# A change to a kernel

A Trainium2 kernel in raw Bass. Each change is traced through the code before it is run; then its result is given, and at the end why.

## The inputs

From the reference program:

~~~python
kernel_name = 'mk_conv_preact_d1_conv_nchw256_r4_00f009'
_drawn_inputs = setup_inputs
def setup_inputs(seed: int=0):
    np.random.seed(seed)
    _w = jnp.asarray
    def _rec_inputs():
        import jax
        import jax.numpy as jnp
        _gk = jax.random.key(seed)
        x = -0.0002091 + 1 * jax.random.normal(jax.random.fold_in(_gk, 1), (32, 64, 56, 56), jnp.float32)
        return x
    x = _rec_inputs()
    def _L0_conv_setup():
        import jax, jax.numpy as jnp
        import numpy as np
        BOUND = 1.0
        key = jax.random.key(seed)
        kx, kw = jax.random.split(key)
        x = jax.random.normal(kx, (32, 64, 56, 56), dtype=jnp.float32)
        fan_in = 64 * 3 * 3
        fan_out = 64 * 3 * 3
        std = 2.0 * np.sqrt(2.0 / (fan_in + fan_out))
        W = jax.random.normal(kw, (64, 64, 3, 3), dtype=jnp.float32) * std
        return {'x': x, 'W': W}
    _L0_conv_all = _L0_conv_setup()
    _L0_conv_in = {k: v for k, v in _L0_conv_all.items() if k in ('W',)}
    del _L0_conv_all
    return {'x': x, 'L0_conv_W': _L0_conv_in['W']}
def setup_inputs(seed=0):
    import zlib
    import numpy as np
    out = dict(_drawn_inputs(seed))
    spreads = {}
    factors = {}
    for name, (base, spread) in spreads.items():
        noise = np.random.default_rng([zlib.crc32(name.encode()), seed]).standard_normal(out[name].shape)
        drawn = base * np.exp(spread * noise) if base else spread * noise
        out[name] = jnp.asarray(drawn.astype(out[name].dtype))
    for name, factor in factors.items():
        out[name] = (out[name] * factor).astype(out[name].dtype)
    return out
~~~

## The kernel

This version passes the check below. Lines that stand in the diff are not repeated here, as marked.

~~~python
from contextlib import ExitStack
from dataclasses import dataclass
import concourse.bass as bass
from concourse import mybir
F32 = mybir.dt.float32
F16 = mybir.dt.float16
ALU = mybir.AluOpType
ACT = mybir.ActivationFunctionType
GROUPS = 32
EPS = 1e-5
SCALE = 2.0 ** 9
QUARTER = 0.25 / SCALE ** 2
XRING = 8
HRING = 3
NRING = 2
# ... lines 16 to 30 stand in the diff
    assert 2 * C == 128 and CO == C and C // GROUPS == 2 and KH == KW == 3 and H == W == 56 and B % 2 == 0
    assert (C // GROUPS) * H * W * SCALE ** 2 < 65504.0 ** 2
    HW = H * W
    TAPS = KH * KW
    BR = 7
    BN = BR * W
# ... lines 37 to 63 stand in the diff
    SHARED = 8
    PIECES = [(0, 16), (16, 32), (32, 48), (48, 56)]
    NPIECE = len(PIECES)
    with ExitStack() as ctx:
        def sb(name, shape, dt):
            return ctx.enter_context(nc.sbuf_tensor(name, shape, dt))
        def sem(name):
            return ctx.enter_context(nc.semaphore(name))
# ... lines 72 to 78 stand in the diff
        ident = sb("ident", [CO, CO], F16)
        filler = sb("filler", [128, 448], F16)
        stats = sb("stats", [128, 2 * NSTAT, 6], F32)
# ... lines 82 to 88 stand in the diff
        w_loaded = sem("w_loaded")
        w_signed = sem("w_signed")
        ident_step = sem("ident_step")
        filler_ready = sem("filler_ready")
        eps_ready = sem("eps_ready")
        w_turned = sem("w_turned")
        w_ready = sem("w_ready")
        blocks_ready = sem("blocks_ready")
        coef_step = sem("coef_step")
        var_ready = sem("var_ready")
        std_ready = sem("std_ready")
        coef_ready = sem("coef_ready")
        xnorm_early = sem("xnorm_early")
        hi_early = sem("hi_early")
        lo_early = sem("lo_early")
# ... lines 104 to 110 stand in the diff
        add_done = sem("add_done")
        def at(t, a, b):
            return t[:, a * W:b * W]
        def both(t, k):
            return t[2 * k:2 * k + 2].rearrange("b c h w -> (b c) (h w)")
# ... lines 116 to 121 stand in the diff
            a, b = PIECES[n]
            eng.dma_start(at(xbuf[:, k % XRING, :], a, b), at(both(x, k), a, b)).then_inc(loaded[k % XRING][n], 16)
        @block.sync
        def _(sp):
            for k in range(AHEAD):
                for n in range(NPIECE):
                    start_load(sp, k, n)
                if k == 0:
# ... lines 130 to 163 stand in the diff
        def _(pool):
            nc.gpsimd.memset(ident[:], 0.0).then_inc(ident_step, 1)
            pool.wait_ge(ident_step, 1)
            nc.gpsimd.affine_select(out=ident[:], in_=ident[:], compare_op=ALU.not_equal, fill=1.0,
                                    base=0, pattern=[[-1, CO]], channel_multiplier=1).then_inc(ident_step, 1)
            def lo(k, c):
                a, b = chunks(k)[c]
                pool.wait_ge(xnorm_ready, chunks_before(k) + c)
# ... lines 172 to 191 stand in the diff
            nc.scalar.activation(warm[:], eps[:], ACT.Sqrt, bias=eps[:])
            act.wait_ge(w_loaded, 16)
            nc.scalar.sign(w_sign[:], w_raw[:]).then_inc(w_signed, 1)
            def deviation(k):
                act.wait_ge(var_ready, k + 1)
                nc.scalar.activation(std[:], own[:, 1:2], ACT.Sqrt, bias=eps[:], scale=QUARTER).then_inc(std_ready, 1)
            def normalise(k, c):
                a, b = chunks(k)[c]
                s = k % XRING
                nc.scalar.activation(at(xnorm[:, k % NRING, :], a, b), at(xbuf[:, s, :], a, b), ACT.Identity,
                                     bias=coef[:, s, 1:2], scale=coef[:, s, 0:1]).then_inc(xnorm_ready, 1)
            def hi(k, c):
                a, b = chunks(k)[c]
                if (k, c) == (0, 0):
                    b = SHARED
# ... lines 207 to 220 stand in the diff
            act.wait_ge(w_turned, 1)
# ... lines 222 to 231 stand in the diff
                    hi(k, c)
                    if (k, c) == (0, 0):
                        w_copy(1)
# ... lines 235 to 256 stand in the diff
                dve.wait_ge(coef_step, 4 * k + 1)
                nc.vector.bn_aggr(own[:], stats[:]).then_inc(var_ready, 1)
# ... lines 259 to 272 stand in the diff
                dve.wait_ge(coef_ready, 2)
                nc.vector.tensor_scalar(at(halves[:, 0, 0, :], SHARED, b), at(xbuf[:, 0, :], SHARED, b),
                                        coef[:, 0, 0:1], coef[:, 0, 1:2], ALU.mult, ALU.add).then_inc(hi_early, 1)
                nc.vector.tensor_scalar(at(xnorm[:, 0, :], a, b), at(xbuf[:, 0, :], a, b),
                                        coef[:, 0, 0:1], coef[:, 0, 1:2], ALU.mult, ALU.add).then_inc(xnorm_early, 1)
                dve.wait_ge(hi_early, 1)
                dve.wait_ge(hi_ready, 1)
# ... lines 280 to 327 stand in the diff
                for _ in range(rounds):
                    for n, (lanes, cols) in enumerate(((LOW, LOW), (HIGH, HIGH), (LOW, HIGH), (HIGH, LOW))):
                        pe.matmul(psum[cols, 3 + 4 * (n // 2), 0:448], filler[lanes, 0:CO], filler[lanes, :],
                                  start=True, stop=True)
            pe.wait_ge(loaded[0][0], 16)
            pe.wait_ge(filler_ready, 1)
            warm(WARM_UP)
            pe.wait_ge(ident_step, 2)
            pe.wait_ge(w_signed, 1)
            turned = w_sign[:].rearrange("o (c t) -> o t c", t=TAPS)
            for n, ky in enumerate(TAP_ROWS):
                for kx in range(KW):
                    for lanes in (LOW, HIGH):
                        mm = pe.matmul(psum[lanes, n, kx * CO:(kx + 1) * CO],
# ... lines 342 to 385 stand in the diff
    import concourse.bacc as _bacc
    from concourse import mybir as _mybir
    from concourse.bass_utils import run_bass_kernel_spmd as _run
    nc = _bacc.Bacc("TRN2", target_bir_lowering=False, num_devices=1)
    arrays, args = {}, []
    for name in _INS:
        a = _np.ascontiguousarray(inputs[name])
        arrays[f"in_{name}_dram"] = a
        args.append(nc.dram_tensor(f"in_{name}_dram", a.shape, _mybir.dt.from_np(a.dtype), kind="ExternalInput").ap())
    shape = tuple(inputs["x"].shape)
    args.append(nc.dram_tensor("out_0_dram", shape, _mybir.dt.float32, kind="ExternalOutput").ap())
    conv_preact_kernel(nc, *args)
    r = _run(nc, [arrays], core_ids=[0])
    return r.results[0]["out_0_dram"]
~~~

## The check

Each version is built for the chip and then run in the instruction-level simulator with its race detector on. The run must end, and the outputs must be finite and agree with the reference within bounds. A version can fail by a data race, a semaphore race, a deadlock, NaN or inf, wrong values, a read of memory that it has not written, or a refusal by the build. The simulator fills memory that was never written with NaN and refuses most reads of bytes that still belong to an earlier tile. The race detector takes semaphore waits and drains, with what follows from them, as order. Queue order serves between TensorE's matmuls and transposes, except in the row-tile case below; on another engine it does not order a compute instruction's write after an earlier compute instruction's read, whatever the distance. It also counts as data races, when nothing orders them, two engines on one PSUM bank and 32-partition quadrant, reads included; two matmuls from different row tiles of one tiling mode into one bank and quadrant; and two Pool instructions in which different Q7 cores both read or both write the same 16 partitions, the cores being counted from each operand's start partition. A wait on an engine's compute instruction covers its earlier compute instructions. Most reads of SBUF or PSUM bytes last written under another tensor's name are refused, padding included.

## Change 1, to the kernel above

~~~diff
--- before.py
+++ after.py
@@ -16,15 +16,20 @@
 AHEAD = 4
 WARM_UP = 11
 KEEP_WARM = 7
+WINOGRAD = (2, 5, 8, 11, 14)
 LOW, HIGH, ALL = slice(0, 64), slice(64, 128), slice(0, 128)
 @dataclass(frozen=True)
-class Phase:
+class Block:
     pair: int
-    group: int
+    unit: int
+    bank: int
+    away: bool
     first: int
     rows: int
-    home: int
-    away: int
+    product: int | None = None
+    @property
+    def halfway(self):
+        return 9 if self.product is None else 3
 def conv_preact_kernel(nc: bass.Bass, x: bass.AP, w: bass.AP, out: bass.AP):
     B, C, H, W = x.shape
     CO, _, KH, KW = w.shape
@@ -37,27 +42,57 @@
     STAT = 448
     NSTAT = HW // STAT
     NP = B // 2
-    LAST = 2 * NP - 1
-    phases = []
-    for e in range(2 * NP):
-        first = 28 * (e % 2)
-        here = 2 * (e % 2)
-        if e < LAST:
-            cuts = [(first, 7, here), (first + 14, 7, here + 1)]
-        else:
-            cuts = [(first, 7, here), (first + 14, 4, here + 1), (first + 22, 3, (here + 2) % 4)]
-        phases += [Phase(e // 2, e, row, n, bank, 4 + bank) for row, n, bank in cuts]
-    def phases_before(e):
-        return 2 * e + (e > LAST)
-    def by_scalar(e):
-        return e % 2 == 1 and e != LAST
-    def moves_before(e):
-        return sum(by_scalar(i) for i in range(e))
-    def aways_before(e):
-        return sum(not by_scalar(i) for i in range(min(e, LAST)))
+    LAST = NP - 1
+    WROW, WROWS = 25, 18
+    WPAIRS = WROWS // 2
+    WN = WPAIRS * W
+    def home_units(k):
+        if k == LAST:
+            return [[(0, 7), (14, 7)], [(28, 7), (42, 4)], [(50, 3)]]
+        if k in WINOGRAD:
+            return [[(WROW + WROWS, 7), (WROW + WROWS + 7, 6)], [2, 1], [0, 3]]
+        return [[(0, 7), (14, 7)], [(28, 7), (42, 7)]]
+    def away_units(k):
+        if k == LAST:
+            return [[(7, 7), (21, 7)], [(35, 7), (46, 4)], [(53, 3)]]
+        if k in WINOGRAD:
+            return [[(0, 8), (8, 8)], [(16, 9)]]
+        return [[(7, 7), (21, 7)], [(35, 7), (49, 7)]]
+    def home_before(k):
+        return sum(len(home_units(i)) for i in range(k))
+    def away_before(k):
+        return sum(len(away_units(i)) for i in range(k))
+    def home_blocks_before(k, i=0):
+        return (sum(len(u) for j in range(k) for u in home_units(j))
+                + sum(len(u) for u in home_units(k)[:i]) if k < NP else sum(len(u) for j in range(k) for u in home_units(j)))
+    def away_blocks_before(k, i=0):
+        return (sum(len(u) for j in range(k) for u in away_units(j))
+                + sum(len(u) for u in away_units(k)[:i]) if k < NP else sum(len(u) for j in range(k) for u in away_units(j)))
+    def blocks_of(k, away):
+        out = []
+        for i, unit in enumerate(away_units(k) if away else home_units(k)):
+            u = (away_before(k) if away else home_before(k)) + i
+            for j, what in enumerate(unit):
+                bank = 2 * (u % 2) + j + (4 if away else 0)
+                if isinstance(what, int):
+                    out.append(Block(k, u, bank, away, WROW, WROWS, what))
+                else:
+                    out.append(Block(k, u, bank, away, *what))
+        return out
+    def by_scalar(k, i):
+        return k != LAST and (i == 1 or k in WINOGRAD)
+    AWAY = [(k, i) for k in range(NP) for i in range(len(away_units(k)))]
+    def moves_before(u):
+        return sum(by_scalar(*AWAY[v]) for v in range(u))
+    def aways_before(u):
+        return sum(0 if by_scalar(k, i) else len(away_units(k)[i]) if k == LAST and i else 1 for k, i in AWAY[:u])
+    def winograd_before(k):
+        return sum(p < k for p in WINOGRAD)
     def chunks(k):
         if k < 2:
             return [(0, 15), (15, 29), (29, 43), (43, 56)]
+        if k in WINOGRAD:
+            return [(0, 26), (42, 56)]
         return [(0, 29), (29, 56)]
     def chunks_before(k):
         return sum(len(chunks(i)) for i in range(k))
@@ -72,7 +107,14 @@
         xbuf = sb("xbuf", [128, XRING, HW], F32)
         xnorm = sb("xnorm", [128, NRING, HW], F32)
         halves = sb("halves", [128, HRING, 2, HW], F16)
-        moved = sb("moved", [128, 2, 2, BN], F32)
+        moved = sb("moved", [128, 2, 2 * 8 * W], F32)
+        lines = sb("lines", [128, 4 * WN], F32)
+        line_halves = sb("line_halves", [128, 2, 4 * WN], F16)
+        sums_norm = sb("sums_norm", [128, WN], F32)
+        turns = sb("turns", [128, 2, WN], F32)
+        crossings = sb("crossings", [128, 2, WN], F32)
+        w_products = sb("w_products", [128, 4, KW, CO], F16)
+        w_outer = sb("w_outer", [128, KW, CO], F16)
         w_raw = sb("w_raw", [CO, C * TAPS], F32)
         w_sign = sb("w_sign", [CO, C * TAPS], F16)
         w_taps = sb("w_taps", [128, KH, KW, CO], F16)
@@ -82,7 +124,7 @@
         own = sb("own", [128, 2], F32)
         var, std, inv, dev, eps, warm = [sb(name, [128, 1], F32)
                                          for name in ("var", "std", "inv", "dev", "eps", "warm")]
-        coef = sb("coef", [128, XRING, 2], F32)
+        coef = sb("coef", [128, XRING, 3], F32)
         psum = ctx.enter_context(nc.psum_tensor("psum", [128, 8, 512], F32))
         loaded = [[sem(f"loaded{s}_{p}") for p in range(NPIECE)] for s in range(XRING)]
         stored = [sem(f"stored{s}") for s in range(XRING)]
@@ -104,7 +146,17 @@
         xnorm_ready = sem("xnorm_ready")
         hi_ready = sem("hi_ready")
         lo_ready = sem("lo_ready")
-        conv_done = sem("conv_done")
+        lines_made = sem("lines_made")
+        line_hi_ready = sem("line_hi_ready")
+        line_lo_ready = sem("line_lo_ready")
+        sums_norm_ready = sem("sums_norm_ready")
+        sums_lo_ready = sem("sums_lo_ready")
+        outer_ready = sem("outer_ready")
+        products_ready = sem("products_ready")
+        turned = sem("turned")
+        crossed = sem("crossed")
+        home_conv = sem("home_conv")
+        away_conv = sem("away_conv")
         home_done = sem("home_done")
         away_done = sem("away_done")
         move_done = sem("move_done")
@@ -116,6 +168,7 @@
         block = ctx.enter_context(nc.Block())
         ORDER = sorted(range(TAPS), key=lambda t: (abs(t // KW - 1), abs(t % KW - 1)))
         TAP_ROWS = [1, 0, 2]
+        DIFF, STEP, SUM = slice(0, 2 * WN), slice(2 * WN, 3 * WN), slice(3 * WN, 4 * WN)
         def landed(k):
             return 16 * (k // XRING + 1)
         def start_load(eng, k, n):
@@ -130,34 +183,51 @@
                     sp.dma_start(w_raw[:], w.rearrange("o c h w -> o (c h w)")).then_inc(w_loaded, 16)
             def store(k, a, b):
                 sp.dma_start(at(both(out, k), a, b), at(xbuf[:, k % XRING, :], a, b)).then_inc(stored[k % XRING], 16)
-            def store_group(e):
-                sp.wait_ge(home_done, e + 1)
-                if by_scalar(e):
-                    sp.wait_ge(add_done, moves_before(e + 1))
+            def wait_away(k, i):
+                u = away_before(k) + i
+                if by_scalar(k, i):
+                    sp.wait_ge(add_done, moves_before(u + 1))
                 else:
-                    sp.wait_ge(away_done, 2 * aways_before(e + 1))
-                first = 28 * (e % 2)
-                store(e // 2, first, first + 14)
-                store(e // 2, first + 14, first + 28)
+                    sp.wait_ge(away_done, 2 * aways_before(u + 1))
+            def store_unit(k, i):
+                if k in WINOGRAD:
+                    if i == 0:
+                        wait_away(k, 0)
+                        store(k, 0, 16)
+                        sp.wait_ge(home_done, home_before(k) + 1)
+                        store(k, WROW + WROWS, H)
+                    else:
+                        wait_away(k, 1)
+                        store(k, 16, WROW)
+                        sp.wait_ge(home_done, home_before(k) + 3)
+                        store(k, WROW, WROW + WROWS)
+                    return
+                sp.wait_ge(home_done, home_before(k) + i + 1)
+                wait_away(k, i)
+                store(k, 28 * i, 28 * i + 14)
+                store(k, 28 * i + 14, 28 * i + 28)
             def load_ahead(k, n):
                 new = k + AHEAD
                 if new < NP:
-                    sp.wait_ge(conv_done, phases_before(2 * k) + n)
+                    if k in WINOGRAD:
+                        sp.wait_ge(away_conv, away_blocks_before(k) + min(n, 3))
+                    else:
+                        sp.wait_ge(away_conv, away_blocks_before(k) + n)
                     start_load(sp, new, n - 1)
             for k in range(NP):
                 if k >= 1:
-                    store_group(2 * k - 1)
+                    store_unit(k - 1, 1)
                 if XRING <= k + AHEAD < NP:
                     sp.wait_ge(stored[(k + AHEAD) % XRING], 64 * ((k + AHEAD) // XRING))
                 load_ahead(k, 1)
                 load_ahead(k, 2)
-                store_group(2 * k)
+                store_unit(k, 0)
                 load_ahead(k, 3)
                 load_ahead(k, 4)
-            for n, p in enumerate(phases[phases_before(LAST):]):
-                sp.wait_ge(home_done, LAST + 1 + n)
-                sp.wait_ge(away_done, 2 * (aways_before(LAST) + 1 + n))
-                store(NP - 1, p.first, p.first + 2 * p.rows)
+            for n, (first, rows) in enumerate(((28, 14), (42, 8), (50, 6))):
+                sp.wait_ge(home_done, home_before(LAST) + 2 + n)
+                sp.wait_ge(away_done, 2 * (aways_before(away_before(LAST) + 1) + 1 + n))
+                store(LAST, first, first + rows)
             for k in range(NP - XRING, NP):
                 sp.wait_ge(stored[k % XRING], 64 * (k // XRING + 1) + (16 if k == NP - 1 else 0))
         @block.gpsimd
@@ -172,20 +242,78 @@
                 pool.wait_ge(hi_ready, chunks_before(k) + c + 1)
                 nc.gpsimd.tensor_tensor(at(halves[:, k % HRING, 1, :], a, b), at(xnorm[:, k % NRING, :], a, b),
                                         at(halves[:, k % HRING, 0, :], a, b), ALU.subtract).then_inc(lo_ready, 1)
-            def add_away(e):
-                k = e // 2
-                m = moves_before(e)
-                first = 28 * (e % 2)
+            def add_away(k, i):
+                u = away_before(k) + i
+                m = moves_before(u)
                 pool.wait_ge(move_done, 2 * (m + 1))
-                away = at(xbuf[:, k % XRING, :], first, first + 28).rearrange("p (n m) -> p n m", m=2 * BN)[:, :, BN:]
-                nc.gpsimd.tensor_tensor(away, away, moved[:, m % 2], ALU.add).then_inc(add_done, 1)
+                slot = xbuf[:, k % XRING, :]
+                if k in WINOGRAD:
+                    first = away_units(k)[i][0][0]
+                    rows = sum(n for _, n in away_units(k)[i])
+                    away, part = at(slot, first, first + rows), moved[:, m % 2, 0:rows * W]
+                else:
+                    away = at(slot, 28 * i, 28 * i + 28).rearrange("p (n m) -> p n m", m=2 * BN)[:, :, BN:]
+                    part = moved[:, m % 2, 0:2 * BN].rearrange("p (n m) -> p n m", m=BN)
+                nc.gpsimd.tensor_tensor(away, away, part, ALU.add).then_inc(add_done, 1)
+            def make_lines(k):
+                s = k % XRING
+                for n in (1, 2):
+                    pool.wait_ge(loaded[s][n], landed(k))
+                if winograd_before(k):
+                    before = WINOGRAD[winograd_before(k) - 1]
+                    pool.wait_ge(home_done, home_before(before) + 2)
+                    pool.wait_ge(line_lo_ready, winograd_before(k))
+                    pool.wait_ge(sums_norm_ready, winograd_before(k))
+                pairs_of_rows = at(xbuf[:, s, :], WROW, WROW + WROWS).rearrange("p (r m) -> p r m", m=2 * W)
+                odd, even = pairs_of_rows[:, :, 0:W], pairs_of_rows[:, :, W:]
+                nc.gpsimd.tensor_tensor(lines[:, STEP].rearrange("p (r w) -> p r w", w=W), even, odd,
+                                        ALU.subtract).then_inc(lines_made, 1)
+                nc.gpsimd.tensor_tensor(lines[:, DIFF], at(xbuf[:, s, :], WROW - 1, WROW + WROWS - 1),
+                                        at(xbuf[:, s, :], WROW + 1, WROW + WROWS + 1), ALU.subtract).then_inc(lines_made, 1)
+                nc.gpsimd.tensor_tensor(lines[:, SUM].rearrange("p (r w) -> p r w", w=W), odd, even,
+                                        ALU.add).then_inc(lines_made, 1)
+            def lo_sums(k):
+                n = winograd_before(k)
+                pool.wait_ge(sums_norm_ready, n + 1)
+                pool.wait_ge(line_hi_ready, 2 * (n + 1))
+                nc.gpsimd.tensor_tensor(line_halves[:, 1, SUM], sums_norm[:], line_halves[:, 0, SUM],
+                                        ALU.subtract).then_inc(sums_lo_ready, 1)
+            def cross(k):
+                n = winograd_before(k)
+                pool.wait_ge(turned, n + 1)
+                pool.wait_ge(home_done, home_before(k) + 2)
+                if n:
+                    pool.wait_ge(home_done, home_before(WINOGRAD[n - 1]) + 3)
+                nc.gpsimd.tensor_tensor(crossings[:, 0], turns[:, 0], turns[:, 1], ALU.add).then_inc(crossed, 1)
+                nc.gpsimd.tensor_tensor(crossings[:, 1], turns[:, 0], turns[:, 1], ALU.subtract).then_inc(crossed, 1)
+            def weights_of_products():
+                pool.wait_ge(w_ready, KH)
+                middle, above, below = (w_taps[:, n] for n in range(KH))
+                nc.gpsimd.tensor_tensor(w_outer[:], above, below, ALU.add).then_inc(outer_ready, 1)
+                nc.gpsimd.tensor_scalar(w_products[:, 0], above, 1.0 / SCALE, 0.0, ALU.mult, ALU.add).then_inc(products_ready, 1)
+                nc.gpsimd.tensor_scalar(w_products[:, 3], below, -1.0 / SCALE, 0.0, ALU.mult, ALU.add).then_inc(products_ready, 1)
+                pool.wait_ge(outer_ready, 1)
+                nc.gpsimd.tensor_tensor(w_products[:, 1], w_outer[:], middle, ALU.add).then_inc(products_ready, 1)
+                nc.gpsimd.tensor_tensor(w_products[:, 2], w_outer[:], middle, ALU.subtract).then_inc(products_ready, 1)
             for k in range(NP):
                 if k >= 2:
-                    add_away(2 * (k - 2) + 1)
+                    if k - 2 in WINOGRAD:
+                        cross(k - 2)
+                    add_away(k - 2, 1)
+                if k in WINOGRAD:
+                    make_lines(k)
                 for c in range(len(chunks(k))):
                     if (k, c) != (0, 0):
                         lo(k, c)
-            add_away(LAST - 2)
+                if k in WINOGRAD:
+                    lo_sums(k)
+                if k - 1 in WINOGRAD:
+                    add_away(k - 1, 0)
+                if k == 1:
+                    weights_of_products()
+            if LAST - 1 in WINOGRAD:
+                cross(LAST - 1)
+            add_away(LAST - 1, 1)
         @block.scalar
         def _(act):
             act.wait_ge(eps_ready, 1)
@@ -207,25 +335,44 @@
                 s = k % XRING
                 nc.scalar.activation(at(halves[:, k % HRING, 0, :], a, b), at(xbuf[:, s, :], a, b), ACT.Identity,
                                      bias=coef[:, s, 1:2], scale=coef[:, s, 0:1]).then_inc(hi_ready, 1)
-            def move_away(e):
-                m = moves_before(e)
-                bank = 4 + 2 * (e % 2)
-                act.wait_ge(conv_done, phases_before(e + 1))
+            def move_away(k, i):
+                u = away_before(k) + i
+                m = moves_before(u)
+                bank = 4 + 2 * (u % 2)
+                act.wait_ge(away_conv, away_blocks_before(k, i + 1))
                 if m >= 2:
                     act.wait_ge(add_done, m - 1)
+                unit = away_units(k)[i]
+                size = unit[0][1] * W
                 for here, there in ((LOW, HIGH), (HIGH, LOW)):
-                    nc.scalar.mul(moved[here, m % 2], psum[there, bank:bank + 2, 0:BN], 1.0 / SCALE).then_inc(move_done, 1)
-            deviation(0)
+                    nc.scalar.mul(moved[here, m % 2, 0:len(unit) * size].rearrange("p (n m) -> p n m", m=size),
+                                  psum[there, bank:bank + len(unit), 0:size], 1.0 / SCALE).then_inc(move_done, 1)
+            def line_upper(k):
+                n = winograd_before(k)
+                s = k % XRING
+                act.wait_ge(lines_made, 3 * n + 2)
+                if n:
+                    act.wait_ge(home_conv, home_blocks_before(WINOGRAD[n - 1], 3))
+                nc.scalar.activation(line_halves[:, 0, 0:3 * WN], lines[:, 0:3 * WN], ACT.Identity,
+                                     scale=coef[:, s, 0:1]).then_inc(line_hi_ready, 1)
+                act.wait_ge(lines_made, 3 * n + 3)
+                nc.scalar.activation(line_halves[:, 0, SUM], lines[:, SUM], ACT.Identity,
+                                     bias=coef[:, s, 2:3], scale=coef[:, s, 0:1]).then_inc(line_hi_ready, 1)
+                if n:
+                    act.wait_ge(sums_lo_ready, n)
+                nc.scalar.activation(sums_norm[:], lines[:, SUM], ACT.Identity,
+                                     bias=coef[:, s, 2:3], scale=coef[:, s, 0:1]).then_inc(sums_norm_ready, 1)
             def w_copy(n):
                 nc.scalar.copy(w_taps[:, n], psum[:, n, 0:KW * CO].rearrange("p (t o) -> p t o", o=CO)).then_inc(w_ready, 1)
             act.wait_ge(w_turned, 1)
             w_copy(0)
             for k in range(NP):
                 if k >= 2:
-                    move_away(2 * (k - 2) + 1)
-                act.wait_ge(coef_ready, 2 * (k + 1))
+                    move_away(k - 2, 1)
+                act.wait_ge(coef_ready, 3 * (k + 1))
                 if k >= HRING:
-                    act.wait_ge(conv_done, phases_before(2 * (k - HRING + 1)))
+                    act.wait_ge(home_conv, home_blocks_before(k - HRING + 1))
+                    act.wait_ge(away_conv, away_blocks_before(k - HRING + 1))
                 if k >= NRING:
                     act.wait_ge(lo_ready, chunks_before(k - NRING + 1) - 1)
                 for c in range(len(chunks(k))):
@@ -235,22 +382,24 @@
                         w_copy(2)
                     else:
                         normalise(k, c)
+                if k in WINOGRAD:
+                    line_upper(k)
                 if k + 1 < NP:
                     deviation(k + 1)
-            move_away(LAST - 2)
+                if k - 1 in WINOGRAD:
+                    move_away(k - 1, 0)
+            move_away(LAST - 1, 1)
         @block.vector
         def _(dve):
             nc.vector.memset(eps[:], EPS * QUARTER).then_inc(eps_ready, 1)
             nc.vector.memset(filler[:], 1.0).then_inc(filler_ready, 1)
-            def pair_stats(k):
+            def pair_stats(k, some):
                 s = k % XRING
-                for n in range(NSTAT):
-                    a, b = n * STAT, (n + 1) * STAT
+                for n in some:
                     if n % 2 == 0:
                         dve.wait_ge(loaded[s][n // 2], landed(k))
-                    nc.vector.bn_stats(stats[:, n, :], xbuf[:, s, a:b]).then_inc(blocks_ready, 1)
-            def coefficients(k):
-                s = k % XRING
+                    nc.vector.bn_stats(stats[:, n, :], xbuf[:, s, n * STAT:(n + 1) * STAT]).then_inc(blocks_ready, 1)
+            def aggregate(k):
                 dve.wait_ge(blocks_ready, NSTAT * (k + 1))
                 nc.vector.stream_shuffle(stats[:, NSTAT:2 * NSTAT, :], stats[:, 0:NSTAT, :],
                                          [i ^ 1 for i in range(32)]).then_inc(coef_step, 1)
@@ -259,14 +408,18 @@
                 dve.wait_ge(var_ready, k + 1)
                 nc.vector.tensor_scalar(var[:], own[:, 1:2], QUARTER, EPS * QUARTER,
                                         ALU.mult, ALU.add).then_inc(coef_step, 1)
+            def scale(k):
+                s = k % XRING
                 dve.wait_ge(std_ready, k + 1)
                 nc.vector.reciprocal(inv[:], std[:]).then_inc(coef_step, 1)
                 dve.wait_ge(coef_step, 4 * k + 3)
                 nc.vector.tensor_scalar(dev[:], var[:], inv[:], std[:], ALU.mult, ALU.add).then_inc(coef_step, 1)
                 dve.wait_ge(coef_step, 4 * k + 4)
                 nc.vector.reciprocal(coef[:, s, 0:1], dev[:]).then_inc(coef_ready, 1)
-                dve.wait_ge(coef_ready, 2 * k + 1)
+                dve.wait_ge(coef_ready, 3 * k + 1)
                 nc.vector.tensor_scalar(coef[:, s, 1:2], own[:, 0:1], -1.0, coef[:, s, 0:1],
+                                        ALU.mult, ALU.mult).then_inc(coef_ready, 1)
+                nc.vector.tensor_scalar(coef[:, s, 2:3], own[:, 0:1], -2.0, coef[:, s, 0:1],
                                         ALU.mult, ALU.mult).then_inc(coef_ready, 1)
             def early_chunk():
                 a, b = chunks(0)[0]
@@ -280,48 +433,99 @@
                 dve.wait_ge(xnorm_early, 1)
                 nc.vector.tensor_tensor(at(halves[:, 0, 1, :], a, b), at(xnorm[:, 0, :], a, b),
                                         at(halves[:, 0, 0, :], a, b), ALU.subtract).then_inc(lo_early, 1)
-            def add_home(e):
-                bank = 2 * (e % 2)
-                dve.wait_ge(conv_done, phases_before(e + 1))
-                first = 28 * (e % 2)
-                rows = at(xbuf[:, e // 2 % XRING, :], first, first + 28).rearrange("p (n m) -> p n m", m=2 * BN)[:, :, 0:BN]
-                nc.vector.scalar_tensor_tensor(rows, psum[:, bank:bank + 2, 0:BN], 1.0 / SCALE, rows,
+            def add_rows(k, bank, first, rows):
+                part = at(xbuf[:, k % XRING, :], first, first + rows)
+                return nc.vector.scalar_tensor_tensor(part, psum[:, bank, 0:rows * W], 1.0 / SCALE, part, ALU.mult, ALU.add)
+            def add_home(k, i):
+                u = home_before(k) + i
+                bank = 2 * (u % 2)
+                dve.wait_ge(home_conv, home_blocks_before(k, i + 1))
+                if k in WINOGRAD:
+                    (first, rows), (second, fewer) = home_units(k)[i]
+                    add_rows(k, bank, first, rows)
+                    add_rows(k, bank + 1, second, fewer).then_inc(home_done, 1)
+                    return
+                both_rows = at(xbuf[:, k % XRING, :], 28 * i, 28 * i + 28).rearrange("p (n m) -> p n m", m=2 * BN)[:, :, 0:BN]
+                nc.vector.scalar_tensor_tensor(both_rows, psum[:, bank:bank + 2, 0:BN], 1.0 / SCALE, both_rows,
                                                ALU.mult, ALU.add).then_inc(home_done, 1)
-            def add_away(e):
-                bank = 4 + 2 * (e % 2)
-                first = 28 * (e % 2)
-                rows = at(xbuf[:, e // 2 % XRING, :], first, first + 28).rearrange("p (n m) -> p n m", m=2 * BN)[:, :, BN:]
+            def add_away(k, i):
+                u = away_before(k) + i
+                bank = 4 + 2 * (u % 2)
+                dve.wait_ge(away_conv, away_blocks_before(k, i + 1))
+                both_rows = at(xbuf[:, k % XRING, :], 28 * i, 28 * i + 28).rearrange("p (n m) -> p n m", m=2 * BN)[:, :, BN:]
                 for here, there in ((LOW, HIGH), (HIGH, LOW)):
-                    nc.vector.scalar_tensor_tensor(rows[here], psum[there, bank:bank + 2, 0:BN], 1.0 / SCALE, rows[here],
-                                                   ALU.mult, ALU.add).then_inc(away_done, 1)
-            def add_phase(p, n):
-                size = p.rows * W
-                dve.wait_ge(conv_done, phases_before(LAST) + n + 1)
-                rows = at(xbuf[:, p.pair % XRING, :], p.first, p.first + p.rows)
-                nc.vector.scalar_tensor_tensor(rows, psum[:, p.home, 0:size], 1.0 / SCALE, rows,
+                    nc.vector.scalar_tensor_tensor(both_rows[here], psum[there, bank:bank + 2, 0:BN], 1.0 / SCALE,
+                                                   both_rows[here], ALU.mult, ALU.add).then_inc(away_done, 1)
+            def add_last(n, home, away):
+                dve.wait_ge(home_conv, home_blocks_before(LAST, 1) + n + 1)
+                add_rows(LAST, home.bank, home.first, home.rows).then_inc(home_done, 1)
+                dve.wait_ge(away_conv, away_blocks_before(LAST, 1) + n + 1)
+                part = at(xbuf[:, LAST % XRING, :], away.first, away.first + away.rows)
+                for here, there in ((LOW, HIGH), (HIGH, LOW)):
+                    nc.vector.scalar_tensor_tensor(part[here], psum[there, away.bank, 0:away.rows * W], 1.0 / SCALE,
+                                                   part[here], ALU.mult, ALU.add).then_inc(away_done, 1)
+            def line_lower(k):
+                n = winograd_before(k)
+                dve.wait_ge(line_hi_ready, 2 * n + 1)
+                if n:
+                    dve.wait_ge(home_conv, home_blocks_before(WINOGRAD[n - 1], 3))
+                nc.vector.scalar_tensor_tensor(line_halves[:, 1, 0:3 * WN], lines[:, 0:3 * WN], coef[:, k % XRING, 0:1],
+                                               line_halves[:, 0, 0:3 * WN], ALU.mult, ALU.subtract).then_inc(line_lo_ready, 1)
+            def turn(k):
+                u = home_before(k) + 1
+                bank = 2 * (u % 2)
+                n = winograd_before(k)
+                if n:
+                    dve.wait_ge(crossed, 2 * n)
+                dve.wait_ge(home_conv, home_blocks_before(k, 1) + 1)
+                dve.wait_ge(lines_made, 3 * (n + 1))
+                nc.vector.scalar_tensor_tensor(turns[:, 1], psum[:, bank, 0:WN], 1.0 / SCALE, lines[:, STEP],
+                                               ALU.mult, ALU.subtract).then_inc(turned, 1)
+                dve.wait_ge(home_conv, home_blocks_before(k, 1) + 2)
+                nc.vector.scalar_tensor_tensor(turns[:, 0], psum[:, bank + 1, 0:WN], 1.0 / SCALE, lines[:, SUM],
                                                ALU.mult, ALU.add).then_inc(home_done, 1)
-                rows = at(xbuf[:, p.pair % XRING, :], p.first + p.rows, p.first + 2 * p.rows)
-                for here, there in ((LOW, HIGH), (HIGH, LOW)):
-                    nc.vector.scalar_tensor_tensor(rows[here], psum[there, p.away, 0:size], 1.0 / SCALE, rows[here],
-                                                   ALU.mult, ALU.add).then_inc(away_done, 1)
+            def finish(k):
+                u = home_before(k) + 2
+                bank = 2 * (u % 2)
+                n = winograd_before(k)
+                pairs_of_rows = at(xbuf[:, k % XRING, :], WROW, WROW + WROWS).rearrange("p (r m) -> p r m", m=2 * W)
+                dve.wait_ge(crossed, 2 * (n + 1))
+                dve.wait_ge(home_conv, home_blocks_before(k, 3))
+                for j in range(2):
+                    row = nc.vector.scalar_tensor_tensor(
+                        pairs_of_rows[:, :, j * W:(j + 1) * W], crossings[:, j].rearrange("p (r w) -> p r w", w=W), 0.5,
+                        psum[:, bank + j, 0:WN].rearrange("p (r w) -> p r w", w=W), ALU.mult, ALU.add)
+                row.then_inc(home_done, 1)
             for k in range(2):
-                pair_stats(k)
-                coefficients(k)
+                pair_stats(k, range(NSTAT))
+                aggregate(k)
+                scale(k)
                 if k == 0:
                     early_chunk()
             for k in range(NP):
-                if k >= 1:
-                    add_home(2 * k - 1)
+                if 1 <= k < NP - 1:
+                    scale(k + 1)
+                if k >= 1 and k - 1 not in WINOGRAD:
+                    add_home(k - 1, 1)
                 if 1 <= k < NP - 2:
-                    pair_stats(k + 2)
-                add_home(2 * k)
-                add_away(2 * k)
+                    pair_stats(k + 2, range(4))
+                if k - 1 in WINOGRAD:
+                    finish(k - 1)
+                if 1 <= k < NP - 2:
+                    pair_stats(k + 2, range(4, NSTAT))
+                add_home(k, 0)
+                if k not in WINOGRAD:
+                    add_away(k, 0)
                 if k == 0:
-                    pair_stats(2)
+                    pair_stats(2, range(NSTAT))
                 if k < NP - 2:
-                    coefficients(k + 2)
-            for n, p in enumerate(phases[phases_before(LAST):]):
-                add_phase(p, n)
+                    aggregate(k + 2)
+                if k + 1 in WINOGRAD:
+                    line_lower(k + 1)
+                if k in WINOGRAD:
+                    turn(k)
+            for n, (home, away) in enumerate(zip(blocks_of(LAST, False)[2:], blocks_of(LAST, True)[2:])):
+                add_last(n, home, away)
         @block.tensor
         def _(pe):
             def warm(rounds):
@@ -342,44 +546,86 @@
                                        turned[:, ky * KW + kx, :], ident[:], start=True, stop=True)
             mm.then_inc(w_turned, 1)
             warm(KEEP_WARM)
-            def wait_lower(k, c):
-                if (k, c) == (0, 0):
+            def wait_bank(b):
+                if b.unit < 2:
+                    return
+                if not b.away:
+                    pe.wait_ge(home_done, b.unit - 1)
+                elif by_scalar(*AWAY[b.unit - 2]):
+                    pe.wait_ge(move_done, 2 * moves_before(b.unit - 1))
+                else:
+                    pe.wait_ge(away_done, 2 * aways_before(b.unit - 1))
+            def last_chunk(b):
+                k = b.pair
+                return next(n for n, (a, z) in enumerate(chunks(k)) if min(b.first + b.rows, H - 1) < z)
+            def wait_upper(b):
+                k = b.pair
+                if b.product is None:
+                    pe.wait_ge(hi_ready, chunks_before(k) + last_chunk(b) + 1)
+                    if (k, last_chunk(b)) == (0, 0):
+                        pe.wait_ge(hi_early, 1)
+                else:
+                    pe.wait_ge(products_ready, 4)
+                    pe.wait_ge(line_hi_ready, 2 * winograd_before(k) + (2 if b.product == 1 else 1))
+            def wait_lower(b):
+                k = b.pair
+                if b.product == 1:
+                    pe.wait_ge(sums_lo_ready, winograd_before(k) + 1)
+                elif b.product is not None:
+                    pe.wait_ge(line_lo_ready, winograd_before(k) + 1)
+                elif (k, last_chunk(b)) == (0, 0):
                     pe.wait_ge(lo_early, 1)
                 else:
-                    pe.wait_ge(lo_ready, chunks_before(k) + c)
-            for p in phases:
-                k, e = p.pair, p.group
-                end = p.first + 2 * p.rows
-                c = next(n for n, (a, b) in enumerate(chunks(k)) if min(end, H - 1) < b)
-                tiles = [(LOW, LOW, p.first, p.home), (HIGH, HIGH, p.first, p.home),
-                         (LOW, HIGH, p.first + p.rows, p.away), (HIGH, LOW, p.first + p.rows, p.away)]
-                for half in range(2):
-                    if half == 0:
-                        pe.wait_ge(hi_ready, chunks_before(k) + c + 1)
-                        if (k, c) == (0, 0):
-                            pe.wait_ge(hi_early, 1)
-                        old = e - 1 if p.home // 2 != e % 2 else e - 2
-                        if old >= 0:
-                            pe.wait_ge(home_done, old + 1)
-                            if by_scalar(old):
-                                pe.wait_ge(move_done, 2 * moves_before(old + 1))
-                            else:
-                                pe.wait_ge(away_done, 2 * aways_before(old + 1))
+                    pe.wait_ge(lo_ready, chunks_before(k) + last_chunk(b))
+            def step(b, n):
+                half, m = divmod(n, b.halfway)
+                if n == 0:
+                    wait_bank(b)
+                    wait_upper(b)
+                    if b == blocks_of(0, False)[0]:
+                        pe.wait_ge(w_ready, 1)
+                if (n, b) == (KW, blocks_of(0, False)[0]):
+                    pe.wait_ge(w_ready, KH)
+                if n == b.halfway:
+                    wait_lower(b)
+                first_step, last_step = n == 0, n == 2 * b.halfway - 1
+                for lanes, cols in ((LOW, HIGH), (HIGH, LOW)) if b.away else ((LOW, LOW), (HIGH, HIGH)):
+                    if b.product is None:
+                        t = ORDER[m]
+                        dy, dx = t // KW - 1, t % KW - 1
+                        r0, r1 = max(b.first, -dy), min(b.first + b.rows, H - dy)
+                        outs = psum[cols, b.bank, (r0 - b.first) * W:(r1 - b.first) * W].rearrange("p (h w) -> p h w", w=W)
+                        ins = at(halves[lanes, b.pair % HRING, half, :], r0 + dy, r1 + dy).rearrange("p (h w) -> p h w", w=W)
+                        weights = w_taps[lanes, TAP_ROWS.index(dy + 1), dx + 1, :]
                     else:
-                        wait_lower(k, c)
-                    for n, t in enumerate(ORDER):
-                        dy, dx = t // KW - 1, t % KW - 1
-                        if p == phases[0] and half == 0 and n in (0, KW):
-                            pe.wait_ge(w_ready, 1 if n == 0 else KH)
-                        left, right = max(0, -dx), min(W, W - dx)
-                        for lanes, cols, first, b in tiles:
-                            r0, r1 = max(first, -dy), min(first + p.rows, H - dy)
-                            outs = psum[cols, b, 0:p.rows * W].rearrange("p (h w) -> p h w", w=W)
-                            ins = at(halves[lanes, k % HRING, half, :], r0 + dy, r1 + dy).rearrange("p (h w) -> p h w", w=W)
-                            mm = pe.matmul(outs[:, r0 - first:r1 - first, left:right], w_taps[lanes, TAP_ROWS.index(t // KW), t % KW, :],
-                                           ins[:, :, left + dx:right + dx],
-                                           start=(half == 0 and n == 0), stop=(half == 1 and n == TAPS - 1))
-                mm.then_inc(conv_done, 1)
+                        dx = (0, -1, 1)[m]
+                        outs = psum[cols, b.bank, 0:WN].rearrange("p (h w) -> p h w", w=W)
+                        if b.product in (0, 3):
+                            both_rows = line_halves[lanes, half, DIFF].rearrange("p (h m) -> p h m", m=2 * W)
+                            ins = both_rows[:, :, 0:W] if b.product == 0 else both_rows[:, :, W:]
+                        else:
+                            ins = line_halves[lanes, half, STEP if b.product == 2 else SUM].rearrange("p (h w) -> p h w", w=W)
+                        weights = w_products[lanes, b.product, dx + 1, :]
+                    left, right = max(0, -dx), min(W, W - dx)
+                    mm = pe.matmul(outs[:, :, left:right], weights, ins[:, :, left + dx:right + dx],
+                                   start=first_step, stop=last_step)
+                if last_step:
+                    mm.then_inc(away_conv if b.away else home_conv, 1)
+            def columns(b):
+                return b.rows * W if b.product is None else WN
+            for k in range(NP):
+                home, away = blocks_of(k, False), blocks_of(k, True)
+                home_time = away_time = 0
+                h = a = home_step = away_step = 0
+                while h < len(home) or a < len(away):
+                    if h < len(home) and (a == len(away) or home_time <= away_time):
+                        step(home[h], home_step)
+                        home_time += columns(home[h])
+                        h, home_step = (h, home_step + 1) if home_step + 1 < 2 * home[h].halfway else (h + 1, 0)
+                    else:
+                        step(away[a], away_step)
+                        away_time += columns(away[a])
+                        a, away_step = (a, away_step + 1) if away_step + 1 < 2 * away[a].halfway else (a + 1, 0)
 _INS = ["x", "L0_conv_W"]
 def kernel(**inputs):
     import numpy as _np
~~~

### Trace

1. The hunks, in order.
- Constants: adds `WINOGRAD`; `Phase` becomes `Block`.
- Planning: `home_units`, `away_units`, `blocks_of` and new counters; Winograd `chunks` are (0,26), (42,56).
- SBUF: `moved` grows; adds `lines`, `line_halves`, `sums_norm`, `turns`, `crossings`, `w_products`, `w_outer`.
- `coef` gets a third column.
- Semaphores: `conv_done` splits into `home_conv` and `away_conv`; nine more are added.
- `DIFF`, `STEP`, `SUM`: slices of 1008, 504 and 504 columns.
- Sync: `store_unit`, `wait_away`; `load_ahead` waits on `away_conv`.
- Pool: `make_lines`, `lo_sums`, `cross`, `weights_of_products`.
- Scalar: `move_away(k, i)`, `line_upper`; the line `deviation(0)` is removed; the `coef_ready` wait becomes `3 * (k + 1)`.
- Scalar loop tail: calls `line_upper` and `move_away(k - 1, 0)`.
- Vector: `coefficients` splits into `aggregate` and `scale`; `scale` increments `coef_ready` three times.
- Vector: `add_home`, `add_last`, `line_lower`, `turn`, `finish`, a new loop order.
- Tensor: `step` per block, home banks 0-3, away banks 4-7, interleaved by column count.

2. Does SBUF still fit? Bytes per partition: `xbuf` 100352, `xnorm` 25088, `halves` 37632, `moved` 7168, `lines` 8064, `line_halves` 8064, `sums_norm` 2016, `turns` 4032, `crossings` 4032, `w_products` 1536, `w_outer` 384, `w_raw` 2304, `w_sign` 1152, `w_taps` 1152, `ident` 128, `filler` 896, `stats` 336, small tensors 128. The total is 204464. The Trainium skill, "SBUF — State Buffer", gives about 208 KiB usable on trn2, 212992 bytes. About 8 KiB remain.

3. Semaphores: 32 `loaded`, 8 `stored`, 15 from `w_loaded` to `lo_early`, and 18 from `xnorm_ready` to `add_done`. That makes 73, far under 256.

4. Do banks and shapes stay in range? `home_before(15)` = 10·2 + 5·3 = 35, so the last pair's home units 35, 36, 37 take banks 2-3, 0-1, 2. `away_before(15)` = 30, so units 30, 31, 32 take banks 4-5, 6-7, 4. The largest block is (16, 9): 504 fp32, within one bank of 512. `WN` is also 504. `move_away` for unit [(0,8),(8,8)] writes 2·448 = 896 elements, exactly the width of a `moved` slot.

5. Does `last_chunk` always find a chunk? Pair 2, chunks ending at 26 and 56: block (0,8) gives 8 < 26, (16,9) gives 25 < 26, (43,7) gives 50 < 56, (50,6) gives min(56,55) < 56. Product blocks take the other branches of `wait_upper` and `wait_lower`. Every `next` returns.

6. Are the new operands legal? The Pool instructions name `lines`, `xbuf`, `sums_norm`, `line_halves`, `turns`, `crossings`, `w_taps`, `w_outer`, `w_products`, `moved`: all SBUF, all from partition 0. `turn` and `finish` each take one PSUM tensor input, which is the most that the Trainium skill, "PSUM — Partial Sum Buffer", allows a VectorE instruction. `line_lower` has `lines`, `line_halves` and the pointer `coef[:, k % XRING, 0:1]` all starting at partition 0. The name `turned` in the tensor body is a local of that function, so `turn` and `cross` still see the semaphore.

7. What went with the removed `deviation(0)`? The function holds `act.wait_ge(var_ready, k + 1)` and the Sqrt with `.then_inc(std_ready, 1)`. No other printed line increments `std_ready`. The scalar body is printed in full between the kernel listing and the diff. After the change its only call is
`if k + 1 < NP: deviation(k + 1)`
at the end of loop trip k. The added lines that replace the removed one are the end of `move_away` and the definition of `line_upper`; neither calls `deviation`.

8. ScalarE by hand. It waits for `eps_ready` 1, runs the warm Sqrt, waits for `w_loaded` 16, runs `sign`, waits for `w_turned` 1, and runs `w_copy(0)`, so `w_ready` = 1. Trip k = 0 skips `move_away` and reaches `act.wait_ge(coef_ready, 3 * (k + 1))`, a wait for 3. `std_ready` is 0 at this point, and the next `deviation` call lies after this wait.

9. VectorE by hand. Two memsets, then `pair_stats(0, range(NSTAT))` brings `blocks_ready` to 7. `aggregate(0)` runs the shuffle (`coef_step` 1), `bn_aggr` (`var_ready` 1) and the `var` instruction (`coef_step` 2). `scale(0)` opens with `dve.wait_ge(std_ready, k + 1)`, a wait for 1. All three increments of `coef_ready` are inside `scale`, after that wait. Can either engine move? ScalarE needs `coef_ready` 3, which needs `std_ready` 1, which only ScalarE gives and only after passing the `coef_ready` wait. The cycle is closed on every schedule.

10. The other engines at that moment. Pool builds `ident`, skips (0,0), and in `lo(0, 1)` waits for `xnorm_ready` ≥ 1, which comes from ScalarE's `normalise`. TensorE warms up, turns the weights, and in `step(home[0], 0)` reaches `wait_upper`: block (0,7) is in chunk 0, so it waits for `hi_ready` ≥ 1, also from ScalarE's loop. Sync starts 16 loads and the weight load, then `load_ahead(0, 1)` waits for `away_conv` ≥ 1. None of the three increments `std_ready` or `coef_ready`.

11. Can a race come before the stall? `w_copy(0)` now runs without the earlier `var_ready` wait in front of it. It reads PSUM bank 0 after `w_turned`, attached to the last weight matmul, and `warm(KEEP_WARM)` writes banks `3 + 4 * (n // 2)`, that is 3 and 7. The banks differ. It writes `w_taps[:, 0]`, whose readers wait on `w_ready`. On VectorE each read in `aggregate(0)` has its wait: `blocks_ready` 7, `coef_step` 1, `var_ready` 1. The `bn_stats` reads follow `loaded[0][n // 2]` at 16. No unordered pair runs before the stall.

12. The remaining places, briefly; none is reached. `early_chunk` waits for `coef_ready` 2, which is still the `coef[:, 0, 1:2]` write. `scale` waits for `3 * k + 1`: 1, 4, 7, matching three increments per pair. The VectorE order is `aggregate(2)` at k = 0 and `scale(2)` at k = 1, then `aggregate(3)`, so the `coef_step` counts 4k+1, 4k+3, 4k+4 stay in sequence. `make_lines(2)` reads rows 24 to 43, inside pieces 1 and 2 (rows 16-48) that it waits for. `w_products` is written at Pool's k = 1 and read after `products_ready` 4. The loop supplies only 15 increments of `std_ready`, while `scale(15)` would need 16, the same shortfall seen from the last trip.

13. Weighing. Space, banks, semaphore count and operands give no ground for a refusal (steps 2-6). The few instructions that run at the start are ordered (step 11). The cycle of steps 7-9 between `act.wait_ge(coef_ready, 3 * (k + 1))` and `dve.wait_ge(std_ready, k + 1)` at k = 0 is certain and is met before any convolution matmul, store or Winograd instruction, so any fault in those later paths ranks below it. The forecast is a deadlock at the first pair.

Verdict before the run: it deadlocks (chance of passing: 2 in 100).

### Result

The version deadlocked.

~~~text
DeadlockException: Deadlock detected!
simulate(): machine quiescent with 24 timeline(s) still parked — deadlock:
  core 0 I-1520: parked on SemWait { wait: SyncWait { sync_type: semaphore, id: 156, ant_name: Some("hi_ready"), wait_mode: sem_ge_imm, wait_value: Some(1), wait_reg: None }, receive_overhead_ns: 12 }
  core 0 I-322: parked on SemWait { wait: SyncWait { sync_type: semaphore, id: 155, ant_name: Some("xnorm_ready"), wait_mode: sem_ge_imm, wait_value: Some(1), wait_reg: None }, receive_overhead_ns: 8 }
  core 0 I-558: parked on SemWait { wait: SyncWait { sync_type: semaphore, id: 151, ant_name: Some("coef_ready"), wait_mode: sem_ge_imm, wait_value: Some(3), wait_reg: None }, receive_overhead_ns: 8 }
[cut]
~~~

## Trying a fix

Step 7 found the fault, and steps 8 to 10 its effects: the message's `coef_ready` wait for 3 is ScalarE's at pair 0; `xnorm_ready` 1 and `hi_ready` 1 are Pool and TensorE. The message is cut before any `std_ready` line. Pair 0 needs its own `deviation(0)`.

~~~diff
--- before.py
+++ after.py
@@ -365,4 +365,5 @@
             def w_copy(n):
                 nc.scalar.copy(w_taps[:, n], psum[:, n, 0:KW * CO].rearrange("p (t o) -> p t o", o=CO)).then_inc(w_ready, 1)
+            deviation(0)
             act.wait_ge(w_turned, 1)
             w_copy(0)
~~~

`deviation(0)` waits only for `var_ready` 1, which `aggregate(0)` gives before any wait for ScalarE, so `scale(0)` can run and bring `coef_ready` to 3. The loop then supplies `deviation(1)` to `deviation(15)`: 16 increments in all. No space or semaphore is added. The risk is the Winograd path, unreached so far; its bank counts, the order of `cross` and `finish`, and the product algebra agree when followed by hand. A pass is likely. Chance of passing: 88 in 100.

The patched version passed the check.

The pass confirms that `deviation(0)` was what pair 0 lacked; the patched version was not run on a chip. The patch cures the fault: it restores one call and gives up no part of the change. Its wait for `var_ready` 1 stands before `w_copy(0)`, as in the kernel before the change. The call could also stand after `w_copy(0)`, ahead of the loop, as the code reads; no run tested that.

## Why change 1 failed

The rule that decides the case comes from the code: each wait needs its increments issued from a point that does not depend on that wait. The kernel before the change had the same cross waits, with the one on `coef_ready` for 2 instead of 3, and the call ahead of ScalarE's loop kept them from closing into a cycle.

A chip would hang too (not run): the Trainium skill, "Debugging Trainium Hangs", names unsatisfiable semaphore waits as a cause of hangs.

The trace in hindsight. Step 7 decided it by finding that `std_ready` has one producer and that its first call was gone; steps 8 and 9 closed the cycle. The total of 204464 bytes and the 73 semaphores recount correctly, and the build accepted the kernel. The shortfall of step 12, 15 increments against 16, is the same fault and is absent from the patched version. That version's pass also clears, in the simulator only, the Winograd paths that step 12 checked briefly.

To carry over. When a rewrite of an engine's body replaces helper definitions, check that every call standing before the loop survives or that its increments now come from another point that does not depend on the waits they serve, and run trip 0 by hand on both engines of each semaphore handshake, counting increments against the first and last wait.
